# A change to a kernel

A Trainium2 kernel in raw Bass. Each change is traced through the code before it is run; then its result is given, and at the end why.

## The inputs

From the reference program:

~~~python
kernel_name = 'mk_xattn_ffn_d2_seqx_r4_12bc38'
~~~

The reference program's inputs, by name, type and shape:

~~~text
x: float32 [8, 112, 256]
ctx_1024: float32 [8, 375, 256]
_lenS2: int32 [8]
L0_xattn_W: float32 [256, 256]
L0_xattn_b: float32 [256]
L0_ffn_switch_w: float32 [256, 8]
L0_ffn_switch_b: float32 [8]
L0_ffn_w1: float32 [8, 256, 1024]
L0_ffn_b1: float32 [8, 1024]
L0_ffn_w2: float32 [8, 1024, 256]
L0_ffn_b2: float32 [8, 256]
L1_xattn_Wq: float32 [256, 256]
L1_xattn_bq: float32 [256]
L1_xattn_Wk: float32 [256, 256]
L1_xattn_bk: float32 [256]
L1_xattn_Wv: float32 [256, 256]
L1_xattn_bv: float32 [256]
L1_xattn_Wo: float32 [256, 256]
L1_xattn_bo: float32 [256]
L1_ffn_gate_w: float32 [256, 8]
L1_ffn_gate_b: float32 [8]
L1_ffn_w1: float32 [8, 256, 1024]
L1_ffn_b1: float32 [8, 1024]
L1_ffn_w2: float32 [8, 1024, 256]
L1_ffn_b2: float32 [8, 256]
~~~

## The kernel

This version passes the check below. Parts that the changes do not touch are left out, as marked.

~~~python
import concourse.bass as bass
from concourse import mybir
from contextlib import ExitStack
def build_program(nc, A, out):
    f32 = mybir.dt.float32
    bf16 = mybir.dt.bfloat16
    i32 = mybir.dt.int32
    u32 = mybir.dt.uint32
    ALU = mybir.AluOpType
    ACT = mybir.ActivationFunctionType
    AX = mybir.AxisListType
    B, T, D = A["x"].shape
    KL = A["ctx_1024"].shape[1]
    NE = A["L0_ffn_w1"].shape[0]
    FF = A["L0_ffn_w1"].shape[2]
    P = 128
    DC = D // P
    FC = FF // P
    KT = 3
    KP = KL // KT
    NH, HD = 16, D // 16
    HPC = P // HD
    HW = 32
    CAP = int(1.25 * B * T / NE)
    HC = CAP // 2
    N_OVER = 6
    STRIDE = 8 * CAP
    RW = D + 4
    BIG = -16.0e13
    EPS = 1e-5
    SAVES = 3 * 16
    HOPS = (8, 11)
# ... lines 33 to 35 left out
    tok_rows = [nc.dram_tensor("slot_tokens_0", (NE * STRIDE, RW), f32).ap(),
                nc.dram_tensor("slot_tokens_1", (NE * CAP + 2 * B * T, RW), f32).ap()]
    k_parts = nc.dram_tensor("key_parts", (B, P, 8, DC, KL), bf16).ap()
    q_parts = nc.dram_tensor("query_parts", (B, P, 8, DC, T), bf16).ap()
    acc = [nc.dram_tensor("stream_0", (B * T + CAP, D), f32).ap(), nc.dram_tensor("stream_1", (B * T + CAP, D), f32).ap()]
    stack = ExitStack()
    with stack:
        def sb(name, shape, dt=f32):
            return stack.enter_context(nc.sbuf_tensor(name, list(shape), dt))
        def sem(name):
            return stack.enter_context(nc.semaphore(name))
        bank = [stack.enter_context(nc.psum_tensor(f"bank{i}", [P, 512], f32)) for i in range(8)]
# ... lines 48 to 56 left out
        pick_f = sb("pick_f", [P, HPC])
        pick = sb("pick_max", [P, HPC, KP], bf16)
# ... lines 59 to 113 left out
        xtok = [sb(f"xtok{u}", [HC, 2, RW]) for u in range(2)]
        sid = [sb(f"slot_ids{u}", [HC, 2], u32) for u in range(2)]
        xsT = [sb(f"xsT{u}", [P, DC, CAP]) for u in range(2)]
        hT = kpairs[0][:, 0:FC * CAP].rearrange("p (f t) -> p f t", f=FC)
        yT = sb("yT", [P, DC, CAP])
        ytok = [kf[u][0:HC].rearrange("p c t -> p (c t)")[:, 0:2 * D].rearrange("p (g d) -> p g d", g=2) for u in range(2)]
# ... lines 120 to 143 left out
        S = {n: sem(n) for n in (
# ... lines 145 to 153 left out
        LN = [{n: sem(f"ln{k}_{n}") for n in ("stats", "var", "eps", "rstd", "xn")} for k in range(2)] * 2
        R = [{n: sem(f"route{k}_{n}") for n in ("xT_ps", "xT_sb", "g_ps", "step", "best", "hot", "seen", "rank", "wexp",
                                                "row2", "row", "put0", "put1", "saved")} for k in range(2)]
        F = [{n: sem(f"ffn{k}_{n}") for n in ("w1_in0", "w1_in1", "w2_in0", "w2_in1", "x_in0", "x_in1", "xT_ps", "xT_sb",
# ... lines 158 to 160 left out
        def at(ap, i):
            if isinstance(i, int):
                return ap[:, i]
            sub = ap[:, bass.ds(i, 1)]
            names = " ".join("abc"[:len(sub.shape) - 2])
            return sub.rearrange(f"p i {names} -> p (i {names.split()[0]}) {' '.join(names.split()[1:])}")
        def batches(eng):
            yield 0, 0, 0, False, True
            with eng.Fori(0, B // 2 - 1) as it:
                yield it * 2 + 1, 1, it, True, True
                yield it * 2 + 2, 0, it + 1, True, True
            yield B - 1, 1, B // 2 - 1, True, False
        def pairs(eng):
            with eng.Fori(0, B // 2) as it:
                for u in range(2):
                    yield it * 2 + u, u, it
# ... lines 177 to 182 left out
        AHEAD = 12
        MAX1, MAX0 = 7, NH + 1
        GATE, RANK = 480, 488
        def nth(k, b):
            return k // 2 * B + b + 1
        def plain(eng):
            eng.sem_inc(S["passed"], 1)
        def before(u, it):
            return 1 - u, (it if u == 1 else it - 1)
        @block.sync
        def _(sp):
            def load_ctx(b, u):
                sp.dma_start(ctx[u][:], at(ctx_rows, b)).then_inc(S[f"ctx_in{u}"], 16)
            def load_first(k, e, u):
                sp.dma_start(w1[u][:], at(w1_src[k], e)).then_inc(F[k][f"w1_in{u}"], 16)
            def load_second(k, e, u):
                sp.dma_start(w2[u][:], at(w2_src[k], e)).then_inc(F[k][f"w2_in{u}"], 16)
            def load_expert(k, e, u):
                load_first(k, e, u)
                load_second(k, e, u)
            def store_stream(k, b):
                sp.dma_start(acc[k][bass.ds(b * T, T), :], at(x, b)).then_inc(R[k]["saved"], 16)
            def store_keys(b, u):
                sp.wait_ge(S["part_l"], b + 1)
                plain(sp)
                for r in (0, 3, 6):
                    n = min(3, 8 - r)
                    sp.dma_start(k_parts[bass.ds(b, 1), :, r:r + n].rearrange("b p r c t -> p (b r c t)"),
                                 kparts[u][:, 0:n].rearrange("p r c t -> p (r c t)")).then_inc(S[f"parts_saved{u}"], 16)
            def store_queries(b, u, it):
                sp.wait_ge(S["part_l"], B + b + 1)
                plain(sp)
                for r in (0, 3, 6):
                    n = min(3, 8 - r)
                    sp.dma_start(q_parts[bass.ds(b, 1), :, r:r + n].rearrange("b p r c t -> p (b r) (c t)"),
                                 at(qparts[u], it)[:, r // 3].unsqueeze(1).to_broadcast([P, n, DC * T])
                                 ).then_inc(S[f"parts_saved{u}"], 16)
            def load_stack(dst, src, b, u, g):
                sp.dma_start(dst[u][g][:], src[bass.ds(b, 1), :, :, g].rearrange("b (h d) r t -> (d r) (b h) t", d=HD)
                             ).then_inc(S[f"stack_in{u}{g}"], 16)
# ... lines 223 to 230 left out
            def empty_slots(k):
                for e in range(2, NE):
                    sp.dma_start(slots[k][:, e], blank).then_inc(S[f"emptied{k}"], 16)
                sp.dma_start(acc[k][B * T:].rearrange("(p g) d -> p g d", g=2), empty[:, :, 0:D]).then_inc(S[f"emptied{k}"], 16)
            empty_slots(0)
            for u in range(2):
                load_expert(0, u, u)
            with sp.Fori(0, B // 2 - 1) as it:
                for u in range(2):
                    sp.wait_ge(S["o_ps"], it * 2 + u + 1)
                    plain(sp)
                    load_ctx(it * 2 + u + 2, u)
                    sp.wait_ge(S["x1"], it * 2 + u + 1)
                    plain(sp)
                    store_stream(0, it * 2 + u)
                    store_keys(it * 2 + u, u)
            empty_slots(1)
            for b in (B - 2, B - 1):
                sp.wait_ge(S["x1"], b + 1)
                plain(sp)
                store_stream(0, b)
                store_keys(b, b % 2)
            def load_tokens(k, s, u):
                sp.dma_start(xtok[u][:].rearrange("p g d -> p (g d)"), at(slots[k], s)).then_inc(F[k][f"x_in{u}"], 16)
            def load_slots(k):
                for u in range(2):
                    sp.wait_ge(R[k][f"put{u}"], 16 * (1 + (B // 2) * (1 + k)))
                for u in range(2):
                    load_tokens(k, u, u)
            def load_slots_rest(k):
                with sp.Fori(1, NE // 2) as it:
                    for u in range(2):
                        sp.wait_ge(F[k]["up"], it * 8 + 4 * (u - 1))
                        plain(sp)
                        load_first(k, it * 2 + u, u)
                        sp.wait_ge(F[k]["down"], it * 2 + (u - 1))
                        plain(sp)
                        load_second(k, it * 2 + u, u)
                        sp.wait_ge(F[k]["y_sb"], it * 2 + (u - 1))
                        plain(sp)
                        sp.wait_ge(F[k][f"added{u}"], it * 32)
                        plain(sp)
                        load_tokens(k, it * 2 + u, u)
            load_slots(0)
            sp.wait_ge(S["table_set"], 1)
            n_over = sp.value_load(table[0:1, 3, 0:1], min_val=0, max_val=N_OVER)
            with sp.If(n_over > 0):
                for e in range(NE):
                    row = sp.value_load(table[0:1, 2, e:e + 1], min_val=0, max_val=NE * STRIDE - CAP)
                    sp.dma_start(tok_rows[0][bass.ds(row, CAP), :].rearrange("(p g) d -> p (g d)", g=2), blank).then_inc(S["refilled"], 16)
            load_slots_rest(0)
            for j in range(N_OVER):
                u, s = j % 2, NE + j
                with sp.If(n_over > j):
                    e = sp.value_load(table[0:1, 0, j:j + 1], min_val=0, max_val=NE - 1)
                    row = sp.value_load(table[0:1, 1, j:j + 1], min_val=0, max_val=NE * STRIDE - CAP)
                    if j == 0:
                        sp.wait_ge(S["refilled"], 16 * NE)
                    sp.wait_ge(F[0]["up"], 4 * (s - 1))
                    load_first(0, e, u)
                    sp.wait_ge(F[0]["down"], s - 1)
                    load_second(0, e, u)
                    sp.wait_ge(F[0]["y_sb"], s - 1)
                    sp.wait_ge(F[0][f"added{u}"], 32 * (s // 2))
                    sp.dma_start(xtok[u][:].rearrange("p g d -> p (g d)"),
                                 tok_rows[0][bass.ds(row, CAP), :].rearrange("(p g) d -> p (g d)", g=2)).then_inc(F[0][f"x_in{u}"], 16)
            for u in range(2):
                sp.wait_ge(S[f"parts_saved{u}"], SAVES * (B // 2) + 1)
            for u in range(2):
                for g in range(DC):
                    load_stack(kst, k_parts, u, u, g)
            for u in range(2):
                sp.wait_ge(F[0][f"added{u}"], 32 * (NE // 2))
            for j in range(N_OVER):
                with sp.If(n_over > j):
                    sp.wait_ge(F[0][f"added{j % 2}"], 32 * ((NE + j) // 2 + 1))
            for n, (a, b) in enumerate(((0, 1), (1, B))):
                sp.dma_start(x[:, a:b], acc[0][a * T:b * T, :].rearrange("(b t) d -> t b d", t=T)).then_inc(S[f"x2_in{n}"], 16)
            for b in range(2):
                store_queries(b, b, 0)
            for u in range(2):
                sp.wait_ge(S[f"parts_saved{u}"], SAVES * (B // 2 + 1) + 1)
                for g in range(DC):
                    load_stack(qst, q_parts, u, u, g)
            with sp.Fori(1, B // 2) as it:
                for u in range(2):
                    store_queries(it * 2 + u, u, it)
# ... lines 318 to 322 left out
            with sp.Fori(0, B // 2 - 1) as it:
                for u in range(2):
                    b = it * 2 + u
                    for g in range(DC):
                        sp.wait_ge(S["h_sT"], b * NH + (g + 1) * HPC)
                        plain(sp)
                        load_stack(kst, k_parts, b + 2, u, g)
# ... lines 330 to 339 left out
            for u in range(2):
                sp.wait_ge(F[1][f"added{u}"], 32 * (NE // 2))
            sp.dma_start(out.rearrange("b t d -> (b t) d"), acc[1][0:B * T, :]).then_inc(S["out_done"], 16)
            sp.wait_ge(S["out_done"], 16)
        @block.gpsimd
        def _(pool):
            n = [0]
            def step(ins):
                n[0] += 1
                ins.then_inc(S["consts_step"], 1)
                pool.wait_ge(S["consts_step"], n[0])
# ... lines 351 to 357 left out
            pool.iota(pad_i[:], pattern=[[1, 2]], base=B * T, channel_multiplier=2)
            pool.iota(tokid_i[:], pattern=[[T, B]], base=0, channel_multiplier=1).then_inc(S["consts_made"], 1)
            def rsqrt(k, b):
                pool.wait_ge(LN[k]["var"], nth(k, b))
                plain(pool)
                pool.tensor_scalar(lvar[k][:], lmv[k][:, 1:2], EPS, None, ALU.add).then_inc(LN[k]["eps"], 1)
                pool.wait_ge(LN[k]["eps"], nth(k, b))
                pool.tensor_tensor(rstd[k][:], lvar[k][:], neg_half[:], ALU.pow).then_inc(LN[k]["rstd"], 1)
            def scatter(k, b, u):
                pool.wait_ge(R[k]["row"], b + 1)
                plain(pool)
                for c in range(k + 1):
                    pool.indirect_dma_start(
                        out=tok_rows[k], out_offset=bass.IndirectOffsetOnAxis(ap=pos[c][u][:].bitcast(u32), axis=0),
                        in_=xrow[c][u][:], in_offset=None).then_inc(R[k][f"put{u}"], 16)
            def add_results(k, s, u):
                pool.wait_ge(F[k]["y_sb"], s + 1)
                plain(pool)
                for g in range(2):
                    pool.indirect_dma_start(
                        out=acc[k], out_offset=bass.IndirectOffsetOnAxis(ap=sid[u][:, g:g + 1], axis=0),
                        in_=ytok[u][:, g, :], in_offset=None, compute_op=ALU.add).then_inc(F[k][f"added{u}"], 16)
            def added(k, u, it):
                pool.wait_ge(F[k][f"added{u}"], 32 * (it + 1))
            rsqrt(0, 0)
            pool.memset(ones[:], 1.0)
# ... lines 384 to 387 left out
            pool.affine_select(out=tri[:], in_=ones[:], compare_op=ALU.is_ge, fill=0.0, base=0,
                               pattern=[[1, T]], channel_multiplier=-1).then_inc(S["consts_made"], 1)
            pool.wait_ge(S["empty_made"], 1)
            for k in range(2):
# ... lines 392 to 420 left out
            def max_parts(b, g):
                def hop(ins, n):
                    ins.then_inc(S["m_step"], 1)
                    pool.wait_ge(S["m_step"], (b * DC + g) * 4 + n)
                    plain(pool)
                part = [mparts[g][:, r * HPC:(r + 1) * HPC] for r in range(3)]
                pool.wait_ge(S["h_max"], b * NH + (g + 1) * HPC)
                plain(pool)
                hop(pool.tensor_copy(part[0], hmax[g][:]), 1)
# ... lines 430 to 452 left out
        def _(pe):
            mm, tr = nc.tensor.matmul, nc.tensor.transpose
            def turn(bank_out, src):
                for c in range(DC):
                    last = tr(bank_out[:, c * T:(c + 1) * T], src[:, c * P:(c + 1) * P], ident[0:T, 0:T])
                return last
            pe.wait_ge(S["ident_made"], 1)
            def gate_turn(k, b, u, dst):
                pe.wait_ge(LN[1 + 2 * k]["xn"], nth(1 + 2 * k, b))
                turn(dst, xrow[0][u]).then_inc(R[k]["xT_ps"], 1)
            def gate_logits(k, b):
                pe.wait_ge(R[k]["xT_sb"], b + 1)
                for c in range(DC):
                    last = mm(bank[3][0:T, GATE:GATE + NE], xgT[:, c, :], gate_w[:, k, c, :], start=(c == 0), stop=(c == 1))
                last.then_inc(R[k]["g_ps"], 1)
            def gate_ranks(k, b):
                pe.wait_ge(R[k]["hot"], b + 1)
                mm(bank[3][0:T, RANK:RANK + NE], tri[:], hot16[:], start=True, stop=False)
                mm(bank[3][0:T, RANK:RANK + NE], ones[:], seen16[k][:], start=False, stop=True).then_inc(R[k]["rank"], 1)
            def weights():
                pe.wait_ge(S["consts_made"], 2)
                pe.wait_ge(S["weights_in"], 16 * 5)
                for n in range(5):
# ... lines 476 to 487 left out
            def context_turn(b, u, it, c):
                pe.wait_ge(S[f"ctx_in{u}"], 16 * (it + 1))
                for j in range(KT):
                    last = tr(bank[c][:, j * KP:(j + 1) * KP], ctx[u][:, j, c * P:(c + 1) * P], ident[0:KP, 0:KP])
                last.then_inc(S["ctxT_ps"], 1)
            def tokens_turn(b, u):
                pe.wait_ge(LN[0]["xn"], b + 1)
                turn(bank[2], xa[u]).then_inc(S["xT_ps"], 1)
            for c in range(DC):
                context_turn(0, 0, 0, c)
            tokens_turn(0, 0)
            for b, u, it, late, early in batches(pe):
                nit = it + 1 if u else it
                pe.wait_ge(S["ctxT_act"], b + 1)
                pe.wait_ge(S["ctxT_dve"], b + 1)
                pe.wait_ge(S["xT_sb"], b + 1)
                for c in range(DC):
                    last = mm(bank[3][0:T, 0:KL], xT[u][:, c, :], ctxT[u][:, c, :], start=(c == 0), stop=(c == 1))
# ... lines 506 to 520 left out
                def values(j):
                    for c in range(DC):
                        last = mm(bank[6 + j // 2][0:KP, (j % 2) * D:(j % 2 + 1) * D], ctxT[u][:, c, j * KP:(j + 1) * KP],
                                  wT[:, WV, c, :], start=(c == 0), stop=(c == 1))
                    return last
# ... lines 526 to 551 left out
                for c in range(DC):
                    last = mm(bank[7][0:T, D:2 * D], oT[:, c, :], wT[:, W0, c, :], start=(c == 0), stop=(c == 1))
                last.then_inc(S["y_ps"], 1)
                if late:
                    pe.wait_ge(R[0]["seen"], b)
# ... lines 557 to 560 left out
            mm(bank[3][0:T, RANK:RANK + NE], ones[:], seen16[0][:], start=True, stop=True).then_inc(R[0]["rank"], 1)
            def slot_tokens(k, s, u, it):
                pe.wait_ge(F[k][f"x_in{u}"], 16 * (it + 1))
                for c in range(DC):
                    for g in range(2):
                        last = tr(bank[0][:, c * CAP + g * HC:c * CAP + (g + 1) * HC], xtok[u][:, g, c * P:(c + 1) * P],
                                  ident[0:HC, 0:HC])
                last.then_inc(F[k]["xT_ps"], 1)
            def slot_expert(k, s, u, it):
                pe.wait_ge(F[k][f"w1_in{u}"], 16 * (it + 1))
                pe.wait_ge(F[k]["xT_sb"], s + 1)
                for q in range(FC // 2):
                    for r in range(2):
# ... lines 574 to 585 left out
                last.then_inc(F[k]["down"], 1)
            def slot_results(k, s, u):
                pe.wait_ge(F[k]["yT"], s + 1)
                for g in range(2):
                    for c in range(DC):
                        last = tr(bank[6 + u][0:HC, g * D + c * P:g * D + (c + 1) * P], yT[:, c, g * HC:(g + 1) * HC], ident[:])
                last.then_inc(F[k]["y_ps"], 1)
            def experts(k):
                slot_tokens(k, 0, 0, 0)
                with pe.Fori(0, NE // 2 - 1) as it:
                    for u in range(2):
                        slot_expert(k, it * 2 + u, u, it)
                        slot_tokens(k, it * 2 + u + 1, 1 - u, it + u)
                        slot_results(k, it * 2 + u, u)
                slot_expert(k, NE - 2, 0, NE // 2 - 1)
                slot_tokens(k, NE - 1, 1, NE // 2 - 1)
                slot_results(k, NE - 2, 0)
                slot_expert(k, NE - 1, 1, NE // 2 - 1)
                slot_results(k, NE - 1, 1)
# ... lines 605 to 614 left out
            def query_project(b, u):
                pe.wait_ge(S["q_xTs"], b + 1)
                for o in range(DC):
                    for c in range(DC):
                        last = mm(bank[2 + u][:, o * T:(o + 1) * T], wT[:, WQ, c, o * P:(o + 1) * P], xT[u][:, c, :],
                                  start=(c == 0), stop=(c == 1))
                last.then_inc(S["q_ps"], 1)
# ... lines 622 to 627 left out
            def head_scores(b, u, it, h):
                g, j = h // HPC, h % HPC
                if j == 0:
                    pe.wait_ge(S[f"stack_in{u}{g}"], 16 * 2 * (it + 1))
                if not (isinstance(b, int) and b == 0 and h < 3):
                    pe.wait_ge(S["h_max"], b * NH + (h - 2 if h > 2 else (0, -2, -1)[h]))
                mm(bank[h % 3][0:T, 0:KL], qst[u][g][:, j, :], kst[u][g][:, j, :], start=True, stop=True).then_inc(S["h_s"], 1)
            def maxes_turn(b, g):
                pe.wait_ge(S["m_parts"], DC * b + g + 1)
                mm(bank[3][:, 0:T], mparts[g][:], ident16[:], start=True, stop=True).then_inc(S["m_ps"], 1)
# ... lines 638 to 650 left out
            def head_product(b, u, h, late):
                if h == 0:
                    pe.wait_ge(S["vp"], KT * (b + 1))
                    if late:
                        pe.wait_ge(S["h_out"], b)
                pe.wait_ge(S["h_exp"], b * NH + h + 1)
                r = HW * (h % 4)
                for j in range(KT):
                    last = mm(bank[6][r:r + HW, (h // 4) * T:(h // 4 + 1) * T], vpad[u][:, j, h, :],
                              probsT[h % 4][:, j * T:(j + 1) * T], start=(j == 0), stop=(j == KT - 1))
                last.then_inc(S["h_av"], 1)
            def out_tokens(b, u):
                pe.wait_ge(S["h_out"], b + 1)
                for q in range(4):
                    last = tr(bank[7][0:T, q * P:(q + 1) * P], outT[:, q, :], ident[:])
                last.then_inc(S["h_outT"], 1)
            def out_turn(b, u):
                pe.wait_ge(S["h_o"], b + 1)
                turn(bank[7], oa).then_inc(S["e_oT"], 1)
            def out_project(b, u):
                pe.wait_ge(S["e_oTs"], b + 1)
                for c in range(DC):
                    last = mm(bank[7][0:T, D:2 * D], oT[:, c, :], wT[:, WO, c, :], start=(c == 0), stop=(c == 1))
                last.then_inc(S["e_y"], 1)
            before_steps = {2: out_tokens, 4: out_turn, 5: out_project,
                            9: lambda b, u: gate_turn(1, b, u, bank[7][:, 0:D]),
                            10: lambda b, u: gate_logits(1, b), 15: lambda b, u: gate_ranks(1, b)}
            pe.wait_ge(S["pick_made"], 1)
            pe.wait_ge(S["q_sb"], B)
            for h in range(AHEAD):
# ... lines 681 to 705 left out
        def _(act):
            def copy(dst, src):
                return nc.scalar.activation(dst, src, ACT.Copy)
            def col(i):
                return biasT[:, i:i + 1] if isinstance(i, int) else biasT[:, bass.ds(i, 1)]
            def chances(k, b, u):
                act.wait_ge(R[k]["best"], b + 1)
                src, n = ((logit, NE), (top8, 2))[k]
                nc.scalar.activation(wexp[:, 0:n], src[:, 0:n], ACT.Exp, bias=topn[:], accum_out=wsum[:]).then_inc(R[k]["wexp"], 1)
            act.dma_start(lens_i[:], A["_lenS2"].partition_broadcast(T)).then_inc(S["bcast_in"], 16)
            for k in range(2):
                act.dma_start(b_attn[:, k, :], A[("L0_xattn_b", "L1_xattn_bo")[k]].partition_broadcast(T)).then_inc(S["bcast_in"], 16)
                act.dma_start(gate_w[:, k], A[("L0_ffn_switch_w", "L1_ffn_gate_w")[k]].rearrange("(c p) e -> p c e", p=P)).then_inc(S["bcast_in"], 16)
                act.dma_start(gate_b[:, k, :], A[("L0_ffn_switch_b", "L1_ffn_gate_b")[k]].partition_broadcast(T)).then_inc(S["bcast_in"], 16)
            act.dma_start(bv[:], A["L1_xattn_bv"].partition_broadcast(KP)).then_inc(S["bcast_in"], 16)
            for k in range(2):
                act.dma_start(bias_rows[64 * k:64 * k + 64, :],
# ... lines 723 to 728 left out
            def context_copy(b, u):
                act.wait_ge(S["ctxT_ps"], b * DC + 1)
                copy(ctxT[u][:, 0, :], bank[0][:, 0:KL]).then_inc(S["ctxT_act"], 1)
            context_copy(0, 0)
            for b, u, it, late, early in batches(act):
# ... lines 734 to 751 left out
                act.wait_ge(S["pT_ps"], b + 1)
                copy(probsT[0][:], bank[0][0:KP, 0:KT * T]).then_inc(S["pT_sb"], 1)
                if late:
                    chances(0, b - 1, 1 - u)
# ... lines 756 to 782 left out
            def query_bias(b, u, it):
                act.wait_ge(S["q_ps"], b + 1)
                act.wait_ge(S["part_l"], B + b - 1)
                for o in range(DC):
                    last = nc.scalar.activation(qf[u][:, o, :], bank[2 + u][:, o * T:(o + 1) * T], ACT.Identity,
                                                bias=biasT[:, P + 32 + o:P + 33 + o])
                last.then_inc(S["q_sb"], 1)
                act.wait_ge(S["q_sb"], b + 1)
                copy(at(qparts[u], it)[:, 0].rearrange("p (c t) -> p c t", t=T), qf[u]).then_inc(S["part_h"], 1)
# ... lines 792 to 798 left out
            def second_row(b, u):
                act.wait_ge(LN[3]["xn"], nth(3, b))
                copy(xrow[1][u][:, 0:D], xrow[0][u][:, 0:D]).then_inc(R[1]["row2"], 1)
            def maxes_turn(b, g):
                act.wait_ge(S["m_ps"], DC * b + g + 1)
                copy(mT[g][:], bank[3][:, 0:T]).then_inc(S["m_sb"], 1)
            def head_values(b, u, j):
                nc.scalar.activation(vpad[u][:, j, :, 0:HD], at(vals, b * KT + j).rearrange("p (h d) -> p h d", d=HD),
                                     ACT.Copy).then_inc(S["vp"], 1)
            def out_turn(b, u):
                act.wait_ge(S["e_oT"], b + 1)
                copy(oT[:].rearrange("p c t -> p (c t)"), bank[7][:, 0:DC * T]).then_inc(S["e_oTs"], 1)
            def gate_turn(b, u):
                act.wait_ge(R[1]["xT_ps"], b + 1)
                copy(xgT[:].rearrange("p c t -> p (c t)"), bank[7][:, 0:DC * T]).then_inc(R[1]["xT_sb"], 1)
            act.wait_ge(S["v_sb"], 2 * B)
            act.wait_ge(S["vpad_made"], 1)
# ... lines 816 to 841 left out
        def _(dve):
            v = nc.vector
            done = [0]
            def link(ins):
                done[0] += 1
                ins.then_inc(S["chain"], 1)
                dve.wait_ge(S["chain"], done[0])
            def flat(ap):
                return ap.rearrange("p c t -> p (c t)")
            def moments(k, b):
                plain(dve)
                v.bn_stats(lstat[k][:], at(x, b)).then_inc(LN[k]["stats"], 1)
                dve.wait_ge(LN[k]["stats"], nth(k, b))
                plain(dve)
                v.bn_aggr(lmv[k][:], lstat[k][:]).then_inc(LN[k]["var"], 1)
            def normalise(k, b, dst):
                dve.wait_ge(LN[k]["rstd"], nth(k, b))
                v.tensor_scalar(dst, at(x, b), lmv[k][:, 0:1], rstd[k][:], ALU.subtract, ALU.mult).then_inc(LN[k]["xn"], 1)
            def gate_norm(k, b, u, it):
                dve.wait_ge(R[k][f"put{u}"], it * 16 * (k + 1) + 16)
                normalise(1 + 2 * k, b, xrow[0][u][:, 0:D])
            def gate_turn(k, b, u, src):
                dve.wait_ge(R[k]["xT_ps"], b + 1)
                v.tensor_copy(flat(xgT[:]), src).then_inc(R[k]["xT_sb"], 1)
            def hop(k, ins):
                ins.then_inc(R[k]["step"], 1)
            def hopped(k, b, n):
                dve.wait_ge(R[k]["step"], b * HOPS[k] + n)
                plain(dve)
            def choose_logits(k, b):
                dve.wait_ge(R[k]["g_ps"], b + 1)
                hop(k, v.tensor_tensor(logit[:], bank[3][0:T, GATE:GATE + NE], gate_b[:, k, :], ALU.add))
            def choose_best(k, b):
                hopped(k, b, 1)
                hop(k, v.max(top8[:], logit[:]))
            def choose_index(k, b):
                hopped(k, b, 2)
                v.tensor_scalar(topn[:], top8[:, 0:1], -1.0, None, ALU.mult).then_inc(R[k]["best"], 1)
                hop(k, v.max_index(topi[:], top8[:], logit[:]))
            def choose_number(k, b):
                hopped(k, b, 3)
                hop(k, v.tensor_copy(topf[:], topi[:, 0:2]))
            def choose_hot(k, b):
                hopped(k, b, 4)
                for c in range(k + 1):
                    last = v.tensor_scalar(hot[:, c], eidx[:], topf[:, c:c + 1], None, ALU.is_equal)
                hop(k, last)
            def choose_sum(k, b):
                hopped(k, b, 5)
                if k == 0:
                    v.tensor_copy(hot16[:], hot[:, 0]).then_inc(R[k]["hot"], 1)
                else:
                    v.tensor_tensor(hot16[:], hot[:, 0], hot[:, 1], ALU.add).then_inc(R[k]["hot"], 1)
            def place_number(k, b, u):
                for c in range(k + 1):
                    v.tensor_copy(xrow[c][u][:, D:D + 1], tokid[:, bass.ds(b, 1)])
                dve.wait_ge(R[k]["wexp"], b + 1)
                hop(k, v.reciprocal(rb[:, 0:1], wsum[:]))
            def place_weight(k, b, u):
                hopped(k, b, 6)
                if k == 0:
                    v.tensor_copy(xrow[0][u][:, D + 1:D + 2], rb[:, 0:1])
                else:
                    for c in range(2):
                        v.tensor_tensor(xrow[c][u][:, D + 1:D + 2], wexp[:, c:c + 1], rb[:, 0:1], ALU.mult)
            def place_ranks(k, b):
                dve.wait_ge(R[k]["rank"], b + 1)
                v.scalar_tensor_tensor(rt[0][:], hot[:, 0], 1.0, bank[3][0:T, RANK:RANK + NE], ALU.mult, ALU.mult,
                                       accum_out=rs[:, 0:1])
                if k == 1:
                    v.scalar_tensor_tensor(rt[1][:], hot[:, 1], 1.0, bank[3][0:T, RANK:RANK + NE], ALU.mult, ALU.mult,
                                           accum_out=rs[:, 1:2])
                dve.wait_ge(R[k]["hot"], b + 1)
                hop(k, v.tensor_tensor(seen[k][:], seen[k][:], hot16[:], ALU.add))
            def place_row(k, b):
                hopped(k, b, 7)
                v.tensor_copy(seen16[k][:], seen[k][:]).then_inc(R[k]["seen"], 1)
                if k == 0:
                    hop(k, v.scalar_tensor_tensor(ra[:, 0:1], topf[:, 0:1], float(STRIDE), rs[:, 0:1], ALU.mult, ALU.add))
                else:
                    v.tensor_scalar(keep[:], rs[:], float(CAP), None, ALU.is_le)
                    hop(k, v.scalar_tensor_tensor(ra[:], topf[:], float(CAP), rs[:], ALU.mult, ALU.add))
            def place_shift(b):
                hopped(1, b, 8)
                hop(1, v.tensor_tensor(ra[:], ra[:], at(trash, b), ALU.subtract))
            def place_keep(b):
                hopped(1, b, 9)
                hop(1, v.tensor_tensor(ra[:], ra[:], keep[:], ALU.mult))
            def place_back(b):
                hopped(1, b, 10)
                hop(1, v.tensor_tensor(ra[:], ra[:], at(trash, b), ALU.add))
            def place_done(k, b, u):
                hopped(k, b, HOPS[k])
                if k == 1:
                    dve.wait_ge(R[k]["row2"], b + 1)
                for c in range(k + 1):
                    last = v.tensor_scalar(pos[c][u][:], ra[:, c:c + 1], -1.0, None, ALU.add)
                last.then_inc(R[k]["row"], 1)
# ... lines 940 to 943 left out
            link(v.memset(empty[:], 0.0))
            dve.wait_ge(S["consts_made"], 1)
            v.tensor_copy(empty[:, :, D], pad_i[:]).then_inc(S["empty_made"], 1)
            link(v.tensor_copy(kpos[:], kpos_i))
# ... lines 948 to 953 left out
            def split_rest(n, whole, parts):
                dve.wait_ge(S["part_h"], n + 1)
                v.tensor_tensor(whole, whole, parts[:, 0], ALU.subtract).then_inc(S["part_r"], 1)
            def split_second(n, whole, parts):
                dve.wait_ge(S["part_r"], n + 1)
                v.tensor_copy(parts[:, 1], whole).then_inc(S["part_m"], 1)
            def split_third(n, whole, parts):
                dve.wait_ge(S["part_m"], n + 1)
                v.tensor_tensor(parts[:, 2], whole, parts[:, 1], ALU.subtract).then_inc(S["part_l"], 1)
            def split(n, whole, parts):
                for part in (split_rest, split_second, split_third):
                    part(n, whole, parts)
            def split_queries(b, u, it):
                split(B + b, qf[u], at(qparts[u], it).rearrange("p r (c t) -> p r c t", t=T))
            def tokens_norm(b, u):
                normalise(0, b, xa[u][:])
            def tokens_bias(b):
                dve.wait_ge(LN[0]["xn"], b + 1)
                v.tensor_tensor(at(x, b), at(x, b), b_attn[:, 0, :], ALU.add).then_inc(S["xb"], 1)
            def mask_keys(b):
                v.tensor_scalar(kmask[:], kpos[:], lens[:, bass.ds(b, 1)], BIG, ALU.is_ge, ALU.mult).then_inc(S["kmask_set"], 1)
            def context_copy(b, u):
                dve.wait_ge(S["ctxT_ps"], b * DC + 2)
                v.tensor_copy(ctxT[u][:, 1, :], bank[1][:, 0:KL]).then_inc(S["ctxT_dve"], 1)
            def tokens_copy(b, u):
                dve.wait_ge(S["xT_ps"], b + 1)
                v.tensor_copy(flat(xT[u][:]), bank[2][:, 0:DC * T]).then_inc(S["xT_sb"], 1)
            mask_keys(0)
            tokens_bias(0)
# ... lines 983 to 995 left out
            for b, u, it, late, early in batches(dve):
# ... lines 997 to 1002 left out
                dve.wait_ge(S["s_rowmax"], b + 1)
                v.tensor_scalar(rowmax[u][:], rowmax[u][:], 1.0 / 16, None, ALU.mult).then_inc(S["s_max"], 1)
                if late:
                    gate_norm(0, b - 1, *before(u, it))
# ... lines 1007 to 1023 left out
                dve.wait_ge(S["v_ps"], b * 2 + 1)
                v.tensor_tensor(vals[:, bass.ds(b * KT, 2), :], bank[6][0:KP, :].rearrange("p (j d) -> p j d", d=D),
                                bv[:].unsqueeze(1).to_broadcast([KP, 2, D]), ALU.add).then_inc(S["v_sb"], 1)
                if late:
                    choose_sum(0, b - 1)
                    place_number(0, b - 1, 1 - u)
                dve.wait_ge(S["v_ps"], b * 2 + 2)
                v.tensor_tensor(at(vals, b * KT + 2), bank[7][0:KP, 0:D], bv[:], ALU.add).then_inc(S["v_sb"], 1)
                if early:
                    tokens_norm(b + 1, 1 - u)
                if late:
                    place_weight(0, b - 1, 1 - u)
                    place_ranks(0, b - 1)
                if early:
                    tokens_bias(b + 1)
                if late:
                    place_row(0, b - 1)
                if early:
                    context_copy(b + 1, 1 - u)
                    tokens_copy(b + 1, 1 - u)
                if late:
                    place_done(0, b - 1, 1 - u)
                dve.wait_ge(S["y_ps"], b + 1)
                dve.wait_ge(S["xb"], b + 1)
                dve.wait_ge(S["esum_inv"], b + 1)
                v.scalar_tensor_tensor(at(x, b), bank[7][0:T, D:2 * D], esinv[:], at(x, b), ALU.mult, ALU.add).then_inc(S["x1"], 1)
                dve.wait_ge(S["x1"], b + 1)
                moments(1, b)
            dve.wait_ge(S["consts_made"], 2)
            v.tensor_copy(pick[:], pick_f[:].unsqueeze(2).to_broadcast([P, HPC, KP])).then_inc(S["pick_made"], 1)
            gate_norm(0, B - 1, 1, B // 2 - 1)
            gate_turn(0, B - 1, 1, bank[2][:, D:D + DC * T])
            for step in (choose_logits, choose_best, choose_index, choose_number, choose_hot, choose_sum):
                step(0, B - 1)
            place_number(0, B - 1, 1)
            place_weight(0, B - 1, 1)
            place_ranks(0, B - 1)
            place_row(0, B - 1)
            place_done(0, B - 1, 1)
            split(B - 1, kf[1][:], kparts[1])
            dve.wait_ge(R[0]["rank"], B + 1)
            link(v.tensor_copy(total[:], bank[3][0:T, RANK:RANK + NE]))
            link(v.memset(ofl[:], 0.0))
            link(v.tensor_scalar(ocum[:, 0], total[:], float(CAP), None, ALU.is_gt))
            for j in range(2, N_OVER + 1):
                link(v.scalar_tensor_tensor(ocum[:, (j + 1) % 2], total[:], float(CAP * j), ocum[:, j % 2], ALU.is_gt, ALU.add))
            a, c = (N_OVER + 1) % 2, N_OVER % 2
            link(v.tensor_copy(ocum[:, 2], ocum[:, a]))
            for hop_by in (1, 2, 4):
                v.tensor_copy(ocum[:, c, 0:hop_by], ocum[:, a, 0:hop_by])
                link(v.tensor_tensor(ocum[:, c, hop_by:], ocum[:, a, hop_by:], ocum[:, a, 0:NE - hop_by], ALU.add))
                a, c = c, a
            link(v.tensor_tensor(oat[:], ocum[:, a].unsqueeze(1).to_broadcast([T, N_OVER, NE]),
                                 eidx[:, 0:N_OVER].unsqueeze(2).to_broadcast([T, N_OVER, NE]), ALU.is_le))
            link(v.tensor_reduce(ofl[:, 0, 0:N_OVER], oat[:], axis=AX.X, op=ALU.add))
            link(v.tensor_scalar(ofl[:, 0], ofl[:, 0], float(NE - 1), None, ALU.min))
            link(v.tensor_tensor(oat[:], oat[:], ocum[:, 2].unsqueeze(1).to_broadcast([T, N_OVER, NE]), ALU.mult))
            link(v.tensor_reduce(ofl[:, 1, 0:N_OVER], oat[:], axis=AX.X, op=ALU.add))
            link(v.tensor_tensor(ofl[:, 1], eidx[:], ofl[:, 1], ALU.subtract))
            link(v.tensor_scalar(ofl[:, 1], ofl[:, 1], 1.0, float(CAP), ALU.add, ALU.mult))
            link(v.scalar_tensor_tensor(ofl[:, 1], ofl[:, 0], float(STRIDE), ofl[:, 1], ALU.mult, ALU.add))
            link(v.tensor_scalar(ofl[:, 1], ofl[:, 1], float(NE * STRIDE - CAP), None, ALU.min))
            link(v.tensor_scalar(ofl[:, 2], total[:], float(CAP), None, ALU.max))
            link(v.scalar_tensor_tensor(ofl[:, 2], eidx[:], float(STRIDE), ofl[:, 2], ALU.mult, ALU.add))
            link(v.tensor_copy(ofl[:, 3, 0:1], ocum[:, a, NE - 1:NE]))
            v.tensor_copy(table[:], ofl[:]).then_inc(S["table_set"], 1)
            def slot_tokens(k, s, u):
                dve.wait_ge(F[k]["xT_ps"], s + 1)
                v.tensor_copy(flat(xsT[u][:]), bank[0][:, 0:DC * CAP]).then_inc(F[k]["xT_sb"], 1)
            def slot_results(k, s, u, it):
                if not (isinstance(it, int) and it == 0):
                    dve.wait_ge(F[k][f"added{u}"], it * 32)
                v.tensor_copy(sid[u][:], xtok[u][:, :, D]).then_inc(F[k]["id"], 1)
                dve.wait_ge(F[k]["y_ps"], s + 1)
                for g in range(2):
                    last = v.tensor_scalar(ytok[u][:, g, :], bank[6 + u][0:HC, g * D:(g + 1) * D],
                                           xtok[u][:, g, D + 1:D + 2], None, ALU.mult)
                last.then_inc(F[k]["y_sb"], 1)
            def experts(k):
                slot_tokens(k, 0, 0)
                for u in range(2):
                    slot_tokens(k, u + 1, 1 - u)
                    slot_results(k, u, u, 0)
                with dve.Fori(1, NE // 2 - 1) as it:
                    for u in range(2):
                        slot_tokens(k, it * 2 + u + 1, 1 - u)
                        slot_results(k, it * 2 + u, u, it)
                slot_tokens(k, NE - 1, 1)
                slot_results(k, NE - 2, 0, NE // 2 - 1)
                slot_results(k, NE - 1, 1, NE // 2 - 1)
            dve.wait_ge(S["part_l"], B)
            experts(0)
            n_over = dve.value_load(table[0:1, 3, 0:1], min_val=0, max_val=N_OVER)
            for j in range(N_OVER):
                with dve.If(n_over > j):
                    slot_tokens(0, NE + j, j % 2)
                    slot_results(0, NE + j, j % 2, (NE + j) // 2)
            dve.wait_ge(S["x2_in0"], 16)
            moments(2, 0)
            normalise(2, 0, xa[0][:])
            for b, u, it, late, early in batches(dve):
                if early:
                    if not late:
                        dve.wait_ge(S["x2_in1"], 16)
                    moments(2, b + 1)
                dve.wait_ge(LN[2]["xn"], nth(2, b))
                v.tensor_tensor(at(x, b), at(x, b), b_attn[:, 1, :], ALU.add).then_inc(S["xo"], 1)
                if early:
                    if late:
                        dve.wait_ge(S["q_xT"], b)
                    normalise(2, b + 1, xa[1 - u][:])
# ... lines 1135 to 1137 left out
            def head_max(b, h):
                g, j = h // HPC, h % HPC
                if j == 0 and not (isinstance(b, int) and b == 0):
                    dve.wait_ge(S["m_parts"], b * DC + g - 1)
                dve.wait_ge(S["h_s"], b * NH + h + 1)
                v.tensor_reduce(hmax[g][:, j:j + 1], bank[h % 3][0:T, 0:KL], axis=AX.X, op=ALU.max).then_inc(S["h_max"], 1)
            def out_tokens(b, u, it):
                dve.wait_ge(S["h_outT"], b + 1)
                o = bank[7][0:T, :].rearrange("p (h w) -> p h w", w=HW)
                v.reciprocal(rinv[:].unsqueeze(2), o[:, :, HD:HD + 1]).then_inc(S["h_rinv"], 1)
                dve.wait_ge(S["h_rinv"], b + 1)
                v.tensor_tensor(oa[:].rearrange("p (h d) -> p h d", d=HD), o[:, :, 0:HD],
                                rinv[:].unsqueeze(2).to_broadcast([T, NH, HD]), ALU.mult).then_inc(S["h_o"], 1)
            def out_add(b, u, it):
                dve.wait_ge(S["e_y"], b + 1)
                dve.wait_ge(S["xo"], b + 1)
                v.tensor_tensor(at(x, b), bank[7][0:T, D:2 * D], at(x, b), ALU.add).then_inc(S["x3"], 1)
                dve.wait_ge(S["x3"], b + 1)
                moments(3, b)
            before_steps = {2: (out_tokens,), 5: (out_add,), 8: (lambda b, u, it: gate_norm(1, b, u, it),),
                            10: (lambda b, u, it: choose_logits(1, b), lambda b, u, it: choose_best(1, b)),
                            11: (lambda b, u, it: choose_index(1, b),),
                            12: (lambda b, u, it: choose_number(1, b), lambda b, u, it: choose_hot(1, b)),
                            13: (lambda b, u, it: choose_sum(1, b),),
                            14: (lambda b, u, it: place_number(1, b, u), lambda b, u, it: place_weight(1, b, u)),
                            15: (lambda b, u, it: place_ranks(1, b), lambda b, u, it: place_row(1, b)),
                            16: (lambda b, u, it: place_shift(b), lambda b, u, it: place_keep(b)),
                            17: (lambda b, u, it: place_back(b), lambda b, u, it: place_done(1, b, u))}
            for h in range(AHEAD):
                head_max(0, h)
            for b, u, it, late, early in batches(dve):
                for i in range(NH + 2):
                    if i + AHEAD < NH:
                        head_max(b, i + AHEAD)
                    if early and i >= NH + 2 - AHEAD:
                        head_max(b + 1, i - (NH + 2 - AHEAD))
                    for step in before_steps.get(i, ()) if late else ():
                        step(b - 1, *before(u, it))
            for i in sorted(before_steps):
                for step in before_steps[i]:
                    step(B - 1, 1, B // 2 - 1)
            experts(1)
_INS = ["x", "ctx_1024", "_lenS2", "L0_xattn_W", "L0_xattn_b", "L0_ffn_switch_w", "L0_ffn_switch_b", "L0_ffn_w1",
        "L0_ffn_b1", "L0_ffn_w2", "L0_ffn_b2", "L1_xattn_Wq", "L1_xattn_bq", "L1_xattn_Wk", "L1_xattn_bk",
        "L1_xattn_Wv", "L1_xattn_bv", "L1_xattn_Wo", "L1_xattn_bo", "L1_ffn_gate_w", "L1_ffn_gate_b", "L1_ffn_w1",
        "L1_ffn_b1", "L1_ffn_w2", "L1_ffn_b2"]
def kernel(**inputs):
    import numpy as np
    import concourse.bacc as bacc
    from concourse import mybir as mb
    from concourse.bass_utils import run_bass_kernel_spmd
    nc = bacc.Bacc("TRN2", target_bir_lowering=False, num_devices=1)
    arrays, A = {}, {}
    for name in _INS:
        a = np.ascontiguousarray(inputs[name])
        arrays[f"in_{name}"] = a
        A[name] = nc.dram_tensor(f"in_{name}", a.shape, mb.dt.from_np(a.dtype), kind="ExternalInput").ap()
    out = nc.dram_tensor("out_tokens", A["x"].shape, mb.dt.float32, kind="ExternalOutput").ap()
    build_program(nc, A, out)
    r = run_bass_kernel_spmd(nc, [arrays], core_ids=[0])
    return r.results[0]["out_tokens"]
~~~

## The check

Each version is built for the chip and then run in the instruction-level simulator with its race detector on. The run must end, and the outputs must be finite and agree with the reference within bounds. A version can fail by a data race, a semaphore race, a deadlock, NaN or inf, wrong values, a read of memory that it has not written, or a refusal by the build. The simulator fills memory that was never written with NaN and refuses most reads of bytes that still belong to an earlier tile. The race detector takes semaphore waits and drains, with what follows from them, as order. Queue order serves between TensorE's matmuls and transposes, except in the row-tile case below; on another engine it does not order a compute instruction's write after an earlier compute instruction's read, whatever the distance. It also counts as data races, when nothing orders them, two engines on one PSUM bank and 32-partition quadrant, reads included; two matmuls from different row tiles of one tiling mode into one bank and quadrant; and two Pool instructions in which different Q7 cores both read or both write the same 16 partitions, the cores being counted from each operand's start partition. A wait on an engine's compute instruction covers its earlier compute instructions. Most reads of SBUF or PSUM bytes last written under another tensor's name are refused, padding included.

## Change 1, to the kernel above

~~~diff
--- before.py
+++ after.py
@@ -249,7 +249,8 @@
                 sp.wait_ge(S["x1"], b + 1)
                 plain(sp)
                 store_stream(0, b)
-                store_keys(b, b % 2)
+                if b < B - 1:
+                    store_keys(b, b % 2)
             def load_tokens(k, s, u):
                 sp.dma_start(xtok[u][:].rearrange("p g d -> p (g d)"), at(slots[k], s)).then_inc(F[k][f"x_in{u}"], 16)
             def load_slots(k):
@@ -272,13 +273,14 @@
                         plain(sp)
                         load_tokens(k, it * 2 + u, u)
             load_slots(0)
+            store_keys(B - 1, 1)
+            load_slots_rest(0)
             sp.wait_ge(S["table_set"], 1)
             n_over = sp.value_load(table[0:1, 3, 0:1], min_val=0, max_val=N_OVER)
             with sp.If(n_over > 0):
                 for e in range(NE):
                     row = sp.value_load(table[0:1, 2, e:e + 1], min_val=0, max_val=NE * STRIDE - CAP)
                     sp.dma_start(tok_rows[0][bass.ds(row, CAP), :].rearrange("(p g) d -> p (g d)", g=2), blank).then_inc(S["refilled"], 16)
-            load_slots_rest(0)
             for j in range(N_OVER):
                 u, s = j % 2, NE + j
                 with sp.If(n_over > j):
@@ -1049,8 +1051,6 @@
                 v.scalar_tensor_tensor(at(x, b), bank[7][0:T, D:2 * D], esinv[:], at(x, b), ALU.mult, ALU.add).then_inc(S["x1"], 1)
                 dve.wait_ge(S["x1"], b + 1)
                 moments(1, b)
-            dve.wait_ge(S["consts_made"], 2)
-            v.tensor_copy(pick[:], pick_f[:].unsqueeze(2).to_broadcast([P, HPC, KP])).then_inc(S["pick_made"], 1)
             gate_norm(0, B - 1, 1, B // 2 - 1)
             gate_turn(0, B - 1, 1, bank[2][:, D:D + DC * T])
             for step in (choose_logits, choose_best, choose_index, choose_number, choose_hot, choose_sum):
@@ -1061,8 +1061,32 @@
             place_row(0, B - 1)
             place_done(0, B - 1, 1)
             split(B - 1, kf[1][:], kparts[1])
+            def slot_tokens(k, s, u):
+                dve.wait_ge(F[k]["xT_ps"], s + 1)
+                v.tensor_copy(flat(xsT[u][:]), bank[0][:, 0:DC * CAP]).then_inc(F[k]["xT_sb"], 1)
+            def slot_results(k, s, u, it):
+                if not (isinstance(it, int) and it == 0):
+                    dve.wait_ge(F[k][f"added{u}"], it * 32)
+                v.tensor_copy(sid[u][:], xtok[u][:, :, D]).then_inc(F[k]["id"], 1)
+                dve.wait_ge(F[k]["y_ps"], s + 1)
+                for g in range(2):
+                    last = v.tensor_scalar(ytok[u][:, g, :], bank[6 + u][0:HC, g * D:(g + 1) * D],
+                                           xtok[u][:, g, D + 1:D + 2], None, ALU.mult)
+                last.then_inc(F[k]["y_sb"], 1)
+            def experts(k):
+                for u in range(2):
+                    slot_tokens(k, u + 1, 1 - u)
+                    slot_results(k, u, u, 0)
+                with dve.Fori(1, NE // 2 - 1) as it:
+                    for u in range(2):
+                        slot_tokens(k, it * 2 + u + 1, 1 - u)
+                        slot_results(k, it * 2 + u, u, it)
+                slot_tokens(k, NE - 1, 1)
+                slot_results(k, NE - 2, 0, NE // 2 - 1)
+                slot_results(k, NE - 1, 1, NE // 2 - 1)
             dve.wait_ge(R[0]["rank"], B + 1)
             link(v.tensor_copy(total[:], bank[3][0:T, RANK:RANK + NE]))
+            slot_tokens(0, 0, 0)
             link(v.memset(ofl[:], 0.0))
             link(v.tensor_scalar(ocum[:, 0], total[:], float(CAP), None, ALU.is_gt))
             for j in range(2, N_OVER + 1):
@@ -1087,30 +1111,8 @@
             link(v.scalar_tensor_tensor(ofl[:, 2], eidx[:], float(STRIDE), ofl[:, 2], ALU.mult, ALU.add))
             link(v.tensor_copy(ofl[:, 3, 0:1], ocum[:, a, NE - 1:NE]))
             v.tensor_copy(table[:], ofl[:]).then_inc(S["table_set"], 1)
-            def slot_tokens(k, s, u):
-                dve.wait_ge(F[k]["xT_ps"], s + 1)
-                v.tensor_copy(flat(xsT[u][:]), bank[0][:, 0:DC * CAP]).then_inc(F[k]["xT_sb"], 1)
-            def slot_results(k, s, u, it):
-                if not (isinstance(it, int) and it == 0):
-                    dve.wait_ge(F[k][f"added{u}"], it * 32)
-                v.tensor_copy(sid[u][:], xtok[u][:, :, D]).then_inc(F[k]["id"], 1)
-                dve.wait_ge(F[k]["y_ps"], s + 1)
-                for g in range(2):
-                    last = v.tensor_scalar(ytok[u][:, g, :], bank[6 + u][0:HC, g * D:(g + 1) * D],
-                                           xtok[u][:, g, D + 1:D + 2], None, ALU.mult)
-                last.then_inc(F[k]["y_sb"], 1)
-            def experts(k):
-                slot_tokens(k, 0, 0)
-                for u in range(2):
-                    slot_tokens(k, u + 1, 1 - u)
-                    slot_results(k, u, u, 0)
-                with dve.Fori(1, NE // 2 - 1) as it:
-                    for u in range(2):
-                        slot_tokens(k, it * 2 + u + 1, 1 - u)
-                        slot_results(k, it * 2 + u, u, it)
-                slot_tokens(k, NE - 1, 1)
-                slot_results(k, NE - 2, 0, NE // 2 - 1)
-                slot_results(k, NE - 1, 1, NE // 2 - 1)
+            dve.wait_ge(S["consts_made"], 2)
+            v.tensor_copy(pick[:], pick_f[:].unsqueeze(2).to_broadcast([P, HPC, KP])).then_inc(S["pick_made"], 1)
             dve.wait_ge(S["part_l"], B)
             experts(0)
             n_over = dve.value_load(table[0:1, 3, 0:1], min_val=0, max_val=N_OVER)
@@ -1176,6 +1178,7 @@
             for i in sorted(before_steps):
                 for step in before_steps[i]:
                     step(B - 1, 1, B // 2 - 1)
+            slot_tokens(1, 0, 0)
             experts(1)
 _INS = ["x", "ctx_1024", "_lenS2", "L0_xattn_W", "L0_xattn_b", "L0_ffn_switch_w", "L0_ffn_switch_b", "L0_ffn_w1",
         "L0_ffn_b1", "L0_ffn_w2", "L0_ffn_b2", "L1_xattn_Wq", "L1_xattn_bq", "L1_xattn_Wk", "L1_xattn_bk",
~~~

### Trace

1. The diff, in order.
 - Sync, tail loop: `store_keys(B - 1, 1)` is skipped there (kparts[1], `part_l`, `parts_saved1`).
 - Sync, after `load_slots(0)`: `store_keys(B - 1, 1)` and `load_slots_rest(0)` now precede the `table_set` wait and the blank refill (xtok, w1, w2, tok_rows[0], `refilled`).
 - Vector: the `pick` copy and its `consts_made` wait move from before the last gate to after the table.
 - Vector: the helper definitions move up, and `slot_tokens(0, 0, 0)` leaves `experts` for a place after the `total` copy (bank[0], xsT[0], `xT_ps`, `xT_sb`).
 - Vector, end: `slot_tokens(1, 0, 0)` precedes `experts(1)`.

2. Skipped store: how many key stores occur? The Fori stores b = 0..B-3, the tail stores B-2 into slot 0, and the moved call stores B-1 from slot 1. Each u still gets B/2 stores of 48, so `SAVES * (B // 2) + 1` stays reachable. `B - 1` is odd, as `b % 2` was.

3. Does the later store block Sync for ever? Its wait is `part_l` >= B. `split(B - 1, kf[1][:], kparts[1])` produces it after `place_done`, before Vector waits on `rank` or `xT_ps`. `load_slots(0)` needs put counts of 16*(1+B/2), which come from the Pool scatter after `place_done`. Neither needs the store, so no cycle arises.

4. Could kparts[1] be overwritten before the late DMA reads it? ytok[1] lies in kf[1], which the DMA does not read. hT lies in kpairs[0]. How kparts maps onto kpairs, and ACT's wait before hT, are in left-out lines. The ordering to rely on for a DMA is its completion semaphore (the Trainium skill's DMA page), and the diff removes no wait on `parts_saved1`. Before kst is loaded, Sync waits for both `parts_saved`.

5. `load_slots_rest(0)` first trip, it=1, u=0: `up` >= 4, `down` >= 1, `y_sb` >= 1, `added0` >= 32. For u=1: `up` >= 8, `down` >= 2, `y_sb` >= 2, `added1` >= 32. These come from experts 0 and 1, whose weights and tokens are already loaded. The last trip, it=NE/2-1, needs only slots NE-4+u of `up` and its peers plus one, all earlier than the load being issued. No expert instruction shown waits for `refilled`, and the table is finished on Vector before `experts(0)`. No deadlock.

6. Does the late refill hit rows that are being read? The ordinary slot loads read the first CAP rows of each expert region. A refill starts at e*STRIDE + max(total, CAP), hence beyond them. Scatter writes are ordered by the put waits. The overflow load follows `refilled` >= 16*NE, still waited at j = 0. Sync reads the table after `table_set`, also still waited. Disjoint and ordered.

7. Early `slot_tokens(0, 0, 0)`: it waits `xT_ps` >= 1. TensorE increments `rank` to B+1, then transposes slot 0 once x_in0 is 16. x_in0 follows put counts only, not the table. Lines 605-614 come after `experts` is defined and are unseen, but s=0 needs no `table_set` by any printed line.

8. TensorE may now run `slot_expert(0)` during the table chain. Does it collide on PSUM? Vector's last read outside bank[0] is `total` from bank[3], under `link`, which waits for completion. Its bank[2] and bank[7] reads are earlier, and the `xT_sb` increment covers earlier instructions. The remaining chain works on ofl, ocum, oat, total and table, with no PSUM operand. Slot 1 may enter bank[0] only after `xT_sb` >= 1.

9. The old xT_sb also followed `dve.wait_ge(S["part_l"], B)`. Is split(B-1) still before it? `split_third` was issued earlier, so the xT_sb increment covers it; ACT's copy is covered through the `part_h` wait in `split_rest`. ytok writes remain behind the part_l wait. Whether oat or ocum shares storage with hT or yT depends on declarations left out.

10. Moved `pick`: pick_f is guarded by the `consts_made` wait of 2 that moved with it. The gate steps crossing that wait already ran for earlier batches without it. TensorE waits `pick_made` only after its layer-0 experts, and of those Vector needs only the slot 0 transposes (`xT_ps` >= 1) to reach the copy. The copy has one SBUF tensor input and the same shapes.

11. Call counts: `experts(k)` now starts at slot 1, and each k has one separate slot 0 call. xT_sb therefore rises 1, 2, 3 as before. `link` counts are unaffected because `slot_tokens` uses no chain increment. Vector's own `value_load` of the table follows the `added` waits in `experts`, each of which depends on a `y_sb` later than the table write.

12. Riskiest access: the bank[3] read of `total` beside expert matmuls; the `link` wait before `slot_tokens(0, 0, 0)` closes it. What remains is hidden aliasing around hT and oat. The printed lines show no race, cycle or miscount, so a pass is the forecast.

Verdict before the run: it passes the check (chance of passing: 87 in 100).

### Result

The version passed the check.

## Why change 1 passed

A near version failed with a data race:

~~~text
PsumBankConflict: PSUM bank conflict (core 0): PE WRITE(bank3) and the earlier DVE READ(bank3) both use PSUM bank 3, partitions 0-31, and nothing orders them: the earlier instruction is DVE instruction #311 and engine PE is only synchronized with DVE instructions through #310.
Prior Instruction I-5561 : DVE TensorCopy wait:S[route0_rank]>=9 out=[dt.float32@total_set:[[8, 112], [1, 8]]] in=[dt.float32@bank3_set+488:[[512, 112], [1, 8]]]  update:S[chain]++1
[cut]
~~~

From that version to this one:

~~~diff
--- before.py
+++ after.py
@@ -275,4 +275,5 @@
             load_slots(0)
             store_keys(B - 1, 1)
+            load_slots_rest(0)
             sp.wait_ge(S["table_set"], 1)
             n_over = sp.value_load(table[0:1, 3, 0:1], min_val=0, max_val=N_OVER)
@@ -281,5 +282,4 @@
                     row = sp.value_load(table[0:1, 2, e:e + 1], min_val=0, max_val=NE * STRIDE - CAP)
                     sp.dma_start(tok_rows[0][bass.ds(row, CAP), :].rearrange("(p g) d -> p (g d)", g=2), blank).then_inc(S["refilled"], 16)
-            load_slots_rest(0)
             for j in range(N_OVER):
                 u, s = j % 2, NE + j
@@ -1085,7 +1085,7 @@
                 slot_results(k, NE - 2, 0, NE // 2 - 1)
                 slot_results(k, NE - 1, 1, NE // 2 - 1)
-            slot_tokens(0, 0, 0)
             dve.wait_ge(R[0]["rank"], B + 1)
             link(v.tensor_copy(total[:], bank[3][0:T, RANK:RANK + NE]))
+            slot_tokens(0, 0, 0)
             link(v.memset(ofl[:], 0.0))
             link(v.tensor_scalar(ocum[:, 0], total[:], float(CAP), None, ALU.is_gt))
~~~

The easiest place to break was the new position of `slot_tokens(0, 0, 0)`. Its copy increments `F[0]["xT_sb"]`, which releases TensorE through `pe.wait_ge(F[k]["xT_sb"], s + 1)` into the first expert. The message shows that TensorE then writes bank 3, the bank from which `total` is read; the matmul lines are left out.

In the near version the call stood before `link(v.tensor_copy(total[:], bank[3]...))`. The other difference, the place of `load_slots_rest(0)`, moves only waits and DMA loads on Sync, which neither read nor write PSUM. The message names that copy as DVE instruction #311, with TensorE synchronized only through #310. Most likely #310 is the `xT_sb` copy just before it. The `rank` wait orders only the earlier TensorE write before the read, not a later write after it.

Here the copy comes first, and `link` makes Vector wait on `chain` for its completion before it issues `slot_tokens`. An `xT_sb` of 1 therefore implies that the bank 3 read is over. The deciding rule is in the check and the message: two engines on one PSUM bank and quadrant need an order. The Trainium skill's PSUM page says the same of the chip, where a collision raises an error and can return wrong data. In the kernel before the change, `experts(0)` came after the whole table chain.

The trace in hindsight. The forecast was right. Step 8, taken up again in step 12, decided it: `total` reads bank[3] "under `link`, which waits for completion", before the early `slot_tokens`. The step 5 thresholds recount as 4, 1, 1, 32 for u=0 and 8, 2, 2, 32 for u=1. Step 4 (the `kparts` mapping), step 7 (TensorE lines 605-614) and step 9 (whether oat or ocum shares storage) rested on left-out lines. The pass settles those three doubts for the simulator only; a chip run was not run. Step 8 did not establish that the expert writes bank 3; the near version's message does.

To carry over. When a copy whose semaphore releases TensorE is moved earlier, check that every Vector read of a PSUM bank TensorE may write next has completed before that increment; a wait that orders the earlier write before the read does not protect the read from the next write.
